# A change to a kernel

A Trainium2 kernel in Tile. Each change is traced through the code before it is run; then its result is given, and at the end why.

## The inputs

From the reference program:

~~~python
kernel_name = 'mk_conv_seq_d4_conv_nchw128_8b2629'
~~~

The reference program's inputs, by name, type and shape:

~~~text
x: float32 [4, 128, 64, 64]
L0_conv_Wq: float32 [128, 128]
L0_conv_bq: float32 [128]
L0_conv_Wk: float32 [128, 128]
L0_conv_bk: float32 [128]
L0_conv_Wv: float32 [128, 128]
L0_conv_bv: float32 [128]
L0_conv_gamma: float32 [1]
L1_conv_w_shift1: float32 [128, 128, 3, 3]
L1_conv_w_add1: float32 [128, 128, 3, 3]
L1_conv_bn1_gamma: float32 [128]
L1_conv_bn1_beta: float32 [128]
L1_conv_w_shift2: float32 [128, 128, 3, 3]
L1_conv_w_add2: float32 [128, 128, 3, 3]
L1_conv_bn2_gamma: float32 [128]
L1_conv_bn2_beta: float32 [128]
L2_conv_ln1_w: float32 [128]
L2_conv_ln2_w: float32 [128]
L2_conv_dw_w: float32 [64, 1, 3, 3]
L2_conv_dw_b: float32 [64]
L2_conv_qkvl_w: float32 [128, 64, 1, 1]
L2_conv_qkvl_b: float32 [128]
L2_conv_fc1_w: float32 [512, 128, 1, 1]
L2_conv_fc1_b: float32 [512]
L2_conv_pos_w: float32 [512, 1, 3, 3]
L2_conv_pos_b: float32 [512]
L2_conv_fc2_w: float32 [128, 512, 1, 1]
L2_conv_fc2_b: float32 [128]
L3_conv_illumination: float32 [2, 1, 32, 32]
L3_conv_gradient: float32 [2, 1, 32, 32]
L3_conv_illum_w: float32 [1, 129, 1, 1]
L3_conv_illum_b: float32 [1]
L3_conv_rms_w: float32 [128]
L3_conv_in_proj_w: float32 [512, 128]
L3_conv_conv_w: float32 [256, 1, 4]
L3_conv_conv_b: float32 [256]
L3_conv_x_proj_w: float32 [40, 256]
L3_conv_dt_proj_w: float32 [256, 8]
L3_conv_dt_proj_b: float32 [256]
L3_conv_A_log: float32 [256, 16]
L3_conv_A_b_log: float32 [256, 16]
L3_conv_D_param: float32 [256]
L3_conv_out_proj_w: float32 [128, 256]
L3_conv_ln_w: float32 [128]
L3_conv_ln_b: float32 [128]
L3_conv_alpha: float32 []
L3_conv_gamma: float32 []
~~~

## The kernel

This version passes the check below. Parts that the changes do not touch are left out, as marked.

~~~python
import math
from contextlib import ExitStack
from itertools import chain, islice
import concourse.bass as bass
import concourse.tile as tile
from concourse import mybir
from concourse._compat import with_exitstack
from concourse.masks import make_identity
F32 = mybir.dt.float32
BF16 = mybir.dt.bfloat16
U32 = mybir.dt.uint32
I32 = mybir.dt.int32
AF = mybir.ActivationFunctionType
ALU = mybir.AluOpType
AX = mybir.AxisListType
PSUM = bass.MemoryType.PSUM
DRAM = bass.MemoryType.DRAM
P = 128
# ... lines 19 to 24 left out
NB = N // BK
RB = BK // W
TAPS = 9
# ... lines 28 to 37 left out
    def __init__(self, nc, pool):
        self.pool = pool
        self.ident = pool.tile([P, P], F32, name="ident")
        make_identity(nc, self.ident)
        self.ones = pool.tile([P, P], F32, name="ones")
        nc.vector.memset(self.ones, 1.0)
        self.mean = pool.tile([P, P], F32, name="mean")
        nc.vector.memset(self.mean, 1.0 / P)
        self.eps = pool.tile([P, 1], F32, name="eps")
        nc.vector.memset(self.eps, 1e-5)
        self.one_col = pool.tile([P, 1], F32, name="one_col")
        nc.vector.memset(self.one_col, 1.0)
# ... lines 50 to 53 left out
        nc.scalar.activation(out, out, AF.Exp, scale=-0.5)
# ... lines 55 to 143 left out
                unit[u, "sum"] = sb.tile([P, BK], F32, tag="ssum", name=f"ssum{u}")
                nc.gpsimd.tensor_tensor(unit[u, "sum"], ets[u, 0], at, ALU.add)
            elif j > 1:
                nc.gpsimd.tensor_tensor(unit[u, "sum"], unit[u, "sum"], at, ALU.add)
# ... lines 148 to 155 left out
            nc.tensor.matmul(psm, cm.ones, unit[u, "sum"], start=True, stop=True)
# ... lines 157 to 169 left out
        for _ in keys_and_values(0):
# ... lines 171 to 173 left out
        units = B * NB
# ... lines 175 to 221 left out
        wqs = qp.tile([P, TAPS * P], F32, name=f"{tag}wqf")
# ... lines 223 to 225 left out
def thirds(tc, pool, x, name, bufs=2):
    nc, then = tc.nc, tc.keep_in_program_order
    parts = [pool.tile(x.shape, BF16, tag=f"third{i}", bufs=bufs, name=f"{name}_{i}") for i in range(3)]
    for i in range(2):
        then(nc.scalar.copy(parts[i], x))
        then(nc.vector.tensor_tensor(x if i == 0 else parts[2], x, parts[i], ALU.subtract))
    return parts
def shifted(tc, out, powers, parts, t):
    y, x = divmod(t, 3)
    for i, part in enumerate(parts):
        tc.keep_in_program_order(tc.nc.tensor.matmul(
            out, powers[:, t, :], part[:, y : y + RB, x : x + W],
            start=(t + i == 0), stop=(t == TAPS - 1 and i == 2),
        ))
# ... lines 240 to 242 left out
GROUPS = BK // P
TC = TAPS * P // 3
class Sparse:
    def __init__(self, tc, cm, ctx, w_add, tag, thirds=True):
        self.tc, self.cm, self.tag = tc, cm, tag
        self.raw = tc.keep_in_program_order
        nc = tc.nc
        cp = ctx.enter_context(tc.tile_pool(name=f"{tag}k", bufs=1))
# ... lines 251 to 263 left out
        nc.vector.tensor_reduce(self.high, self.wa, AX.X, ALU.max, negate=True)
        self.low = cp.tile([P, 1], F32, name=f"{tag}low")
        nc.vector.tensor_reduce(self.low, self.wa, AX.X, ALU.min, negate=True)
# ... lines 267 to 278 left out
        self.before = cp.tile([P, P], F32, name=f"{tag}before")
        nc.vector.tensor_scalar(self.before, self.place, self.lane, 1.0, ALU.subtract, ALU.is_gt)
        self.crowded = cp.tile([P, B * N // P], F32, name=f"{tag}crowded")
# ... lines 282 to 289 left out
        for h in range(0, P, W):
            for x in range(3):
                to, of = max(1 - x, 0), max(x - 1, 0)
# ... lines 293 to 327 left out
    def pools(self, ctx, r_bufs):
        def pool(name, bufs, **kw):
            return ctx.enter_context(self.tc.tile_pool(name=f"{self.tag}{name}", bufs=bufs, **kw))
        self.tp = pool("t", 1)
        self.kp = pool("q", 2)
# ... lines 333 to 337 left out
        self.ps_o = pool("po", 2, space=PSUM)
        self.ps_c = pool("pc", 1, space=PSUM)
# ... lines 340 to 342 left out
    def ranks(self, q, v):
        nc, then, u = self.tc.nc, self.tc.keep_in_program_order, f"{self.tag}{q}"
        shape = [P, BK]
# ... lines 346 to 359 left out
        nc, then, u = self.tc.nc, self.tc.keep_in_program_order, f"{self.tag}{q}"
# ... lines 361 to 367 left out
    def listed(self, q, v, near, counts):
        nc, then, u = self.tc.nc, self.tc.keep_in_program_order, f"{self.tag}{q}"
        small, data = [P, GROUPS], [P, GROUPS, TOP]
        def new(shape, name, dtype=F32):
# ... lines 372 to 378 left out
        count = new(small, "count")
        then(nc.vector.tensor_reduce(count, away.rearrange("p (j k) -> p j k", k=P), AX.X, ALU.add))
        then(nc.vector.tensor_scalar(count, count, 1.0 / FAR, float(P), ALU.mult, ALU.add))
        full = new(small, "full")
# ... lines 383 to 385 left out
        pb = self.ps_c.tile([P, 2, GROUPS], F32, tag="cv", name=f"pbase{u}")
        then(nc.tensor.matmul(pb[:, 0, :], self.before, full, start=True, stop=False, skip_group_check=True))
        then(nc.tensor.matmul(pb[:, 1, :], self.cm.ones, full, start=False, stop=True, skip_group_check=True))
        at, where = new(data, "at8"), new(data, "where", U32)
# ... lines 390 to 394 left out
        crowded = self.crowded[:, GROUPS * q : GROUPS * (q + 1)]
        then(nc.vector.tensor_scalar(crowded, pb[:, 1, :], float(P), None, ALU.is_gt))
        base = new(small, "base")
# ... lines 398 to 419 left out
        pl = self.ps_c.tile([P, GROUPS, FIELDS], F32, tag="cv", name=f"plist{u}")
# ... lines 421 to 427 left out
        for _ in range(AFTER):
            yield
        value, of = self.kp.tile(small, F32, tag="value", name=f"value{u}"), new([P, GROUPS, 2], "of")
# ... lines 431 to 435 left out
        hot = self.kp.tile([P, GROUPS, P], F32, tag="hotl", name=f"hotl{u}")
# ... lines 437 to 446 left out
    def slots(self, q, v, key, ranks, size, tag, bufs):
        nc, then, u = self.tc.nc, self.tc.keep_in_program_order, f"{self.tag}{q}"
        n, nw = len(ranks), BK // size
        hot = self.kp.tile([P, n, BK], F32, tag=f"hot{tag}", bufs=bufs, name=f"hot{tag}{u}")
        at = self.kp.tile([P, n, nw], F32, tag=f"at{tag}", bufs=bufs, name=f"at{tag}{u}")
        step = 2
        for l0 in range(0, n, step):
            m = min(step, n - l0)
            hp = self.kp.tile([P, step, BK], F32, tag="hp", bufs=1, name=f"hp{tag}{u}_{l0}")
# ... lines 456 to 466 left out
    def totals(self, q, v, below):
        nc, then, u = self.tc.nc, self.tc.keep_in_program_order, f"{self.tag}{q}"
        sp = self.tp.tile([P, BK], F32, tag="t0", name=f"sp{u}")
        then(nc.vector.scalar_tensor_tensor(sp, below, 1.0, v, ALU.subtract, ALU.mult))
        yield
        pt = self.ps_c.tile([P, GROUPS], F32, tag="cv", name=f"ptot{u}")
        for j in range(GROUPS):
            then(nc.tensor.matmul(
                pt[:, j : j + 1], sp[:, bass.ts(j, P)], self.cm.one_col, start=(j == 0), stop=(j == GROUPS - 1),
                skip_group_check=True,
            ))
        for _ in range(AFTER):
            yield
        total = self.kp.tile([P, GROUPS], F32, tag="total", name=f"total{u}")
        then(nc.vector.tensor_copy(total, pt))
        yield total
    def distance(self, on_act, at, name, weights=None):
        nc, then = self.tc.nc, self.raw
# ... lines 485 to 514 left out
        nc, then = self.tc.nc, self.tc.keep_in_program_order
        ts = self.op.tile([P, TAPS * P], F32, tag="ts", name=f"ts{self.tag}{name}")
# ... lines 517 to 526 left out
    def combine(self, b, n, ts):
        for t in range(TAPS):
# ... lines 529 to 531 left out
            for row, m in spans:
# ... lines 533 to 537 left out
                of = (row - r) * W
# ... lines 539 to 544 left out
def sparse_adder(tc, cm, sp, x_d, wqs, stats, counts, p_d, y_d, tag):
    nc = tc.nc
    then = tc.keep_in_program_order
    with ExitStack() as ctx:
# ... lines 549 to 552 left out
        def fetch(q):
            if q >= blocks:
                return None
            b, k = divmod(q, NB)
            t = xin_pool.tile([P, RB + 2, HP], F32, tag="xin", name=f"{tag}xin{q}")
            then(nc.gpsimd.memset(t[:, :, 0:HP:HP - 1], 0.0))
            if k == 0:
                then(nc.gpsimd.memset(t[:, 0, 1 : 1 + W], 0.0))
            if k == NB - 1:
                then(nc.gpsimd.memset(t[:, RB + 1, 1 : 1 + W], 0.0))
            lo, hi = max(RB * k - 1, 0), min(RB * (k + 1) + 1, H)
            at = lo - (RB * k - 1)
            nc.sync.dma_start(t[:, at : at + hi - lo, 1 : 1 + W], rows(x_d[b])[:, lo:hi, :])
            return t
        near_ranks = [float(l + 1) for l in range(S_NEAR)]
        xins, parts, ready = {q: fetch(q) for q in range(2)}, {}, {}
# ... lines 569 to 572 left out
        def convolved(q):
            xins[q + 2] = fetch(q + 2)
            here = parts.pop(q)
            b, k = divmod(q, NB)
            pc = sp.ps_c.tile([P, BK], F32, tag="cv", name=f"{tag}pc{q}")
            for t in range(TAPS):
                shifted(tc, pc, wqs, here, t)
                yield
            split(q + 1)
            yield
            for _ in range(AFTER):
                yield
            v = pp.tile([P, BK], F32, tag="p", name=f"{tag}p{q}")
            then(nc.vector.tensor_scalar(v, pc, -1.0, None, ALU.mult))
            nc.sync.dma_start(p_d[b, :, bass.ts(k, BK)], v)
            yield v
        def found(q):
# ... lines 590 to 595 left out
            got = []
# ... lines 597 to 605 left out
        def finished(b, k):
            kind = 0 if k == 0 else 2 if k == NB - 1 else 1
# ... lines 608 to 613 left out
        for _ in found(0):
            pass
        groups = blocks * GROUPS
        waiting = None
# ... lines 618 to 623 left out
        steps, due = iter(()), 0.0
        for m in range(groups):
            q, j = divmod(m, GROUPS)
            if j == 0:
                for _ in steps:
                    pass
                below, total, hot_n, at_n, value, lanes, hot_l = ready.pop(q)
                steps = found(q + 1) if q + 1 < blocks else iter(())
            def beside(of):
                nonlocal due
                for waits in list(ripe):
                    waits[0] -= 1
                    if waits[0] == 0:
                        finished(*waits[1:])
                        ripe.remove(waits)
                due += of * 88.0 / per
                while due >= 1.0:
                    due -= 1.0
                    next(steps, None)
# ... lines 643 to 645 left out
            for l in range(S_NEAR):
# ... lines 647 to 652 left out
                if l == 1 and waiting is not None:
# ... lines 654 to 657 left out
            waiting = (m, t, total[:, j : j + 1])
        combined(*waiting)
        for _, b, k in ripe:
            finished(b, k)
def sparse_rest(tc, cm, sp, left, stats, p_d, y_d, tag):
    nc = tc.nc
    F = 4
    with ExitStack() as ctx:
        bp = ctx.enter_context(tc.tile_pool(name=f"{tag}b", bufs=1))
        base = bp.tile([P, F], F32, name=f"{tag}base")
        for l in range(F):
            nc.vector.memset(base[:, l : l + 1], float(1 + l))
        with tc.For_i(0, left, F):
            with ExitStack() as inner_ctx:
# ... lines 672 to 674 left out
                for q in range(B * NB):
# ... lines 676 to 680 left out
                    of = sp.crowded[:, GROUPS * q : GROUPS * (q + 1)].unsqueeze(2).broadcast_to([P, GROUPS, P])
                    far4 = far.rearrange("p (j k) -> p j k", k=P)
                    nc.vector.tensor_tensor(far4, far4, of, ALU.mult)
                    *_, (hot, at) = sp.slots(f"r{q}", v, far, ranks, P, "f", 1)
                    for j in range(GROUPS):
                        m = GROUPS * q + j
                        t = sp.open_rows(f"r{m}")
                        for l in range(F):
                            r = sp.distance(l % 2 == 1, at[:, l, j : j + 1], f"r{m}_{l}")
                            sp.add_far(t, hot[:, l, bass.ts(j, P)], r, l == 0, l == F - 1)
                        n = m % (N // P)
                        sp.combine(b, n, sp.closed(t, f"r{m}", None))
                        for kk in sp.done(n):
                            y = sp.op.tile([P, BK], F32, tag="ev", name=f"{tag}y{b}_{kk}")
                            nc.sync.dma_start(y, y_d[b, :, bass.ts(kk, BK)])
                            nc.vector.tensor_tensor(y, y, sp.bank(b, kk), ALU.subtract)
                            nc.vector.bn_stats(stats[:, NB * b + kk, :], y)
                            nc.sync.dma_start(y_d[b, :, bass.ts(kk, BK)], y)
                nc.vector.tensor_scalar(base, base, float(F), None, ALU.add)
SPAN = N + P
PLAN = (
# ... lines 702 to 704 left out
    (10, ((25, 4), (24, 4), (21, 4), (18, 4), (14, 4), (10, 3), (2, 2), (2, 3), (0, 2), (0, 2))),
)
HELD = tuple(dense + len(packed) for dense, packed in PLAN)
MOST = max(HELD)
# ... lines 709 to 714 stand in the diff
    def __init__(self, rings):
        self.rings = rings
        self.start()
    def start(self):
        self.at = [0.0, 0.0]
        self.tensor = 0.0
        self.free = ([], [])
        self.made = []
# ... lines 723 to 738 left out
    def next(self):
        ends = []
        for e in range(2):
            ring, free = self.rings[e], self.free[e]
            nth = len(free) + sum(f == e for f in self.made) - ring
            late = free[nth] if nth >= 0 else 0.0
            ends.append(max(self.at[e], late) + self.MAKE[e])
        e = 1 if ends[1] < ends[0] else 0
        self.at[e] = ends[e]
        return e
    def used(self, e):
        self.made.append(e)
        self.tensor = max(self.tensor, self.at[e]) + self.USE
        if len(self.made) > 2:
            self.free[self.made.pop(0)].append(self.tensor)
class Paced:
    def __init__(self, tc, pace):
        self.of, self.pace = tc, pace
    def __getattr__(self, name):
        return getattr(self.of, name)
# ... lines 759 to 764 stand in the diff
        self.pace = Pace(RINGS)
        self.tc = Paced(tc, self.pace)
        nc = tc.nc
        self.rows_d, self.taps_d, self.every_d = rows_d, taps_d, every_d
        cp = ctx.enter_context(tc.tile_pool(name=f"{tag}z", bufs=1))
        self.ones = cp.tile([P, P], BF16, name=f"{tag}ones")
        nc.vector.memset(self.ones, 1.0)
# ... lines 772 to 777 left out
        self.line = cp.tile([P, BK], F32, name=f"{tag}line")
        nc.vector.memset(self.line, 1.0)
        self.level = cp.tile([P, 1], F32, name=f"{tag}level")
        nc.vector.tensor_scalar(self.level, self.lane, -1.0, float(P), ALU.mult, ALU.add)
        self.minus = cp.tile([P, 1], F32, name=f"{tag}minus")
        nc.vector.memset(self.minus, -1.0)
# ... lines 784 to 791 left out
        nc.gpsimd.iota(
            self.spot, [[1, 32]], base=0, channel_multiplier=0, allow_small_or_imprecise_dtypes=True
# ... lines 794 to 799 left out
        with tc.tile_pool(name=f"{tag}f", bufs=1) as fp:
# ... lines 801 to 804 left out
            for of in rows_d:
                nc.sync.dma_start(
                    of.rearrange("(r p) c -> p r c", p=P), far.unsqueeze(1).broadcast_to([P, SPAN // P, P])
                )
                nc.sync.dma_start(of[0:1, :], none)
    def pools(self, ctx):
        def pool(name, bufs, **kw):
            return ctx.enter_context(self.tc.tile_pool(name=f"{self.tag}{name}", bufs=bufs, **kw))
        self.bp = pool("b", 4)
        self.qp = pool("q", 1)
        self.xp = pool("x", 2)
        self.ap = pool("a", 2)
        self.kp = pool("k", 2)
        self.lp = pool("l", 1)
        self.hp = pool("h", 6)
        self.rp, self.rings = pool("r", 4), RINGS
        self.gp = pool("g", 4)
        self.op = pool("o", 2)
        self.ps_t = pool("pt", 5, space=PSUM)
        self.ps_o = pool("po", 2, space=PSUM)
        self.ps_c = pool("pc", 1, space=PSUM)
# ... lines 826 to 833 stand in the diff
        groups = N // P
        def fetch(k):
            t = self.xp.tile([P, RB + 2, HP], F32, tag="xin", name=f"xin{u}_{k}")
            then(nc.gpsimd.memset(t[:, :, 0:HP:HP - 1], 0.0))
            if k == 0:
                then(nc.gpsimd.memset(t[:, 0, 1 : 1 + W], 0.0))
            if k == NB - 1:
                then(nc.gpsimd.memset(t[:, RB + 1, 1 : 1 + W], 0.0))
            lo, hi = max(RB * k - 1, 0), min(RB * (k + 1) + 1, H)
            at = lo - (RB * k - 1)
# ... lines 844 to 850 stand in the diff
        classes, state = [], {"rank": None}
        def flagged(i, pc):
            v = self.ap.tile([P, BK], F32, tag="v", name=f"v{u}_{i}")
            then(nc.scalar.activation(v, pc, AF.Identity, scale=-1.0))
            flags = []
            for name, at, op in (("some", 0.0, ALU.not_equal), ("within", self.low, ALU.is_lt), ("over", self.high, ALU.is_le)):
                f = self.ap.tile([P, BK], BF16, tag=name, name=f"{name}{u}_{i}")
                if flags:
                    then(nc.vector.scalar_tensor_tensor(f, v, at, flags[0], op, ALU.mult))
                else:
# ... lines 861 to 882 stand in the diff
                rank, self.line, cls, 0.0 if i == 0 else state["rank"][:, BK - 1 : BK], ALU.mult, ALU.add
            ))
            state["rank"] = rank
# ... lines 886 to 944 stand in the diff
        then(nc.vector.tensor_copy(base, pb[:, 0:1]))
        whole = self.lp.tile([P, 1], I32, tag="a_whole", name=f"whole{u}")
        then(nc.vector.tensor_copy(whole, base))
        then(nc.vector.tensor_scalar(whole, whole, 127, None, ALU.bitwise_and))
        low = self.lp.tile([P, 1], F32, tag="a_low", name=f"low{u}")
        then(nc.vector.tensor_copy(low, whole))
# ... lines 951 to 957 stand in the diff
            then(nc.tensor.matmul(
# ... lines 959 to 968 stand in the diff
        then(nc.vector.tensor_copy(self.number[s], to))
        then(nc.vector.tensor_scalar(self.inside_held[s], to, float(HELD[s] * P - 1), None, ALU.min))
        away = self.lp.tile([P, groups], F32, tag="a_away", name=f"away{u}")
        then(nc.vector.tensor_scalar(away, to, 0.5, 1e6, ALU.is_lt, ALU.mult))
        target = self.qp.tile([P, groups], I32, tag="target", name=f"target{u}")
        then(nc.vector.tensor_tensor(target, to, away, ALU.add))
        yield
        key = f"rows{u}"
        for g in range(groups):
            i, j = divmod(g, groups // 4)
            ins = nc.gpsimd.indirect_dma_start(
                self.rows_d[s], bass.IndirectOffsetOnAxis(ap=target[:, g : g + 1], axis=0), turned[i][:, j, :], None,
                bounds_check=SPAN - 1, oob_is_err=False,
            )
            self.tc.declare_no_dep(ins.ins, group=key, reason="rows of their own")
            self.tc.add_to_no_dep_group(key, ins.ins)
            if g % 4 == 3:
# ... lines 986 to 1029 stand in the diff
        then(nc.vector.tensor_scalar(below, v, self.low, None, ALU.is_ge))
        dead = new([P, P], "dead")
        then(nc.vector.scalar_tensor_tensor(dead, v, self.high, below, ALU.is_le, ALU.max))
        yield
        masked = new([P, P], "masked")
        then(nc.vector.scalar_tensor_tensor(masked, dead, -FAR, v, ALU.mult, ALU.add))
        sp = new([P, P], "sp")
        then(nc.vector.scalar_tensor_tensor(sp, below, 0.5, v, ALU.subtract, ALU.mult))
        yield
        count = new([P, WINS], "count")
        then(nc.vector.tensor_reduce(count, dead.rearrange("p (w j) -> p w j", j=32), AX.X, ALU.add))
        then(nc.vector.tensor_scalar(count, count, -1.0, float(32 - slots), ALU.mult, ALU.add))
        then(nc.vector.tensor_scalar(count, count, 0.0, None, ALU.max))
# ... lines 1043 to 1053 stand in the diff
        for r in range(rounds):
            where = self.lp.tile([P, WINS, 8], U32, tag="where", name=f"where{u}_{r}")
            for w in range(WINS):
                part = masked[:, bass.ts(w, 32)]
                then(nc.vector.max(at[:, r, w, :], part))
                then(nc.vector.max_index(where[:, w, :], at[:, r, w, :], part))
                if r < rounds - 1:
                    then(nc.vector.match_replace(part, at[:, r, w, :], part, -FAR))
                yield
            then(nc.vector.tensor_copy(of[:, r], where))
# ... lines 1064 to 1073 stand in the diff
                hot = self.hp.tile([P, 8, WINS, 32], F32, tag="hot", name=f"hot{u}_{r}")
                then(nc.vector.tensor_tensor(
                    hot[:, :m], self.spot.unsqueeze(1).unsqueeze(1).broadcast_to([P, m, WINS, 32]),
                    of[:, r, :, :m].rearrange("p w l -> p l w").unsqueeze(3).broadcast_to([P, m, WINS, 32]),
                    ALU.is_equal,
                ))
                hots.append(hot)
                yield
        seats = new([P, WINS, kept + P], "seats", BF16)
        then(nc.vector.tensor_tensor(
            seats, self.seat[:, 32 - kept : 32 + P].unsqueeze(1).broadcast_to([P, WINS, kept + P]),
            base.unsqueeze(2).broadcast_to([P, WINS, kept + P]), ALU.is_equal,
        ))
        yield
        shape = [P, rounds, WINS, 8]
        valid = new(shape, "valid")
        then(nc.vector.tensor_scalar(valid, at, -FAR / 2, None, ALU.is_gt))
        val = new(shape, "val")
        then(nc.vector.tensor_tensor(val, at, valid, ALU.mult))
        yield
        what = new([*shape, FIELDS], "what", BF16)
        then(nc.vector.tensor_copy(what[..., 0], val))
        then(nc.vector.tensor_tensor(val, val, what[..., 0], ALU.subtract))
        yield
        then(nc.vector.tensor_copy(what[..., 1], val))
        then(nc.vector.tensor_tensor(what[..., 2], val, what[..., 1], ALU.subtract))
# ... lines 1100 to 1109 stand in the diff
            for l in range(kept):
                r, i = divmod(slots + l, 8)
                then(nc.tensor.matmul(
# ... lines 1113 to 1121 stand in the diff
        then(nc.vector.tensor_copy(meta, pl[:, :, 3:5]))
        self.taken = False
        lanes = self.kp.tile([P, WINS], I32, tag="lanes", name=f"lanes{u}")
        then(nc.vector.tensor_copy(lanes, meta[:, :, 1]))
        yield
        hot_l = self.kp.tile([P, WINS, 32], F32, tag="hotl", name=f"hotl{u}")
        then(nc.vector.tensor_tensor(
            hot_l, self.place[:, 0:32].unsqueeze(1).broadcast_to([P, WINS, 32]),
            meta[:, :, 0:1].broadcast_to([P, WINS, 32]), ALU.is_equal,
        ))
        got.extend((total, below, at, hots, value, lanes, hot_l))
    def sized(self, at, name, weights=None):
        on_act = self.pace.next()
        self.pace.used(on_act)
        return self.distance(on_act == 1, at, name, weights)
    def written(self, t, name, total, to):
        nc, then = self.tc.nc, self.tc.keep_in_program_order
        ts = self.op.tile([P, TAPS * P], F32, tag="ts", name=f"ts{self.tag}{name}")
        for y in range(3):
            if y:
                yield
            then(nc.scalar.activation(ts[:, bass.ts(y, TC)], t[y], AF.Identity, bias=total, scale=2.0))
# ... lines 1144 to 1162 left out
    def dense_unit(self, u, got, beside, after):
        v, total = got
# ... lines 1165 to 1173 left out
    def packed_unit(self, u, slots, got, beside, after):
        total, below, at, hots, value, lanes, hot_l = got
# ... lines 1176 to 1189 left out
        for g in range(4):
            d = self.sized(value[:, g : g + 1], f"{u}_l_{g}", weights[g])
            beside()
# ... lines 1193 to 1195 left out
        return t, total
    def outputs(self, s, number, taps_d, stats, y_d):
        nc, then = self.tc.nc, self.tc.keep_in_program_order
        groups = N // P
        def fetch(g):
            t = self.bp.tile([P, TAPS * P], F32, tag="big", name=f"tr{self.tag}{s}_{g}")
            nc.gpsimd.indirect_dma_start(
                t, None, taps_d, bass.IndirectOffsetOnAxis(ap=number[:, g : g + 1], axis=0)
            )
            return t
        def finished(b, k):
            kind = 0 if k == 0 else 2 if k == NB - 1 else 1
            o = self.op.tile([P, BK], F32, tag="ev", name=f"ev{self.tag}{b}_{k}")
            then(nc.vector.scalar_tensor_tensor(
                o, self.bank(b, k), -1.0, self.edge[:, kind].rearrange("p r w -> p (r w)"), ALU.mult, ALU.subtract
            ))
            then(nc.vector.bn_stats(stats[:, NB * b + k, :], o))
            nc.sync.dma_start(y_d[b, :, bass.ts(k, BK)], o)
        ahead = [fetch(g) for g in range(3)]
        due = []
# ... lines 1216 to 1225 stand in the diff
            yield
def sorted_adder(tc, cm, st, load, wqs, stats, y_d):
    nc = tc.nc
    with ExitStack() as ctx:
        st.pools(ctx)
        waiting = []
        def closed():
            if waiting and next(waiting[0], 1):
                waiting.pop()
        def kept(t, u, total, of_set, at):
            def to(ts):
                nc.sync.dma_start(st.taps_d[of_set][at : at + P, :], ts)
            return st.written(t, u, total, to)
        def opened(s):
            yield from st.arranged(s, wqs, load)
            arranged.add(s)
        arranged = set()
# ... lines 1243 to 1255 stand in the diff
        def prepared(item):
            s, g = item
            def rows(t):
                nc.sync.dma_start(t, st.rows_d[s][P * g : P * g + P, :])
            u = f"{s}_{g}"
            many, packed = PLAN[s]
            if g < many:
                return st.dense(u, rows, ready[item])
            slots, rounds = packed[g - many]
            at = s * MOST + 1 + g - many
            return st.packed(u, rows, slots, rounds, st.bad[:, at : at + 1], ready[item])
# ... lines 1267 to 1315 stand in the diff
                t, total = st.dense_unit(u, got, beside, closed)
            else:
                t, total = st.packed_unit(u, packed[g - many][0], got, beside, closed)
                at_work.pop(0)
            waiting.append(kept(t, u, total, s, P * g))
        st.tied()
        while waiting:
            closed()
        for _ in st.outputs(B - 1, st.inside_held[B - 1], st.taps_d[B - 1], stats, y_d):
            pass
def sorted_rest(tc, cm, st, again, stats, y_d):
    nc = tc.nc
    trips = SPAN // P
    with ExitStack() as ctx:
        bp = ctx.enter_context(tc.tile_pool(name="a2y", bufs=1))
        lanes = bp.tile([P, 1], I32, name="lanes_all")
        nc.vector.tensor_copy(lanes, st.lane)
        with tc.For_i(0, again, 1):
            with ExitStack() as inner_ctx:
                st.pools(inner_ctx)
                for s in range(B):
                    got = []
                    def rows(t):
# ... lines 1339 to 1343 left out
                    t, total = st.dense_unit(f"rest{s}", got, lambda: None, lambda: None)
# ... lines 1345 to 1372 left out
def layer1(ctx, tc, cm, w_shift1, w_add1, g1, b1, w_shift2, w_add2, g2, b2, x1d, p1d, y1d, y2d, rows_d, taps_d, every_d):
# ... lines 1374 to 1386 left out
    with ExitStack() as sparse_ctx:
        qp = sparse_ctx.enter_context(tc.tile_pool(name="a1w", bufs=1))
        wq1 = quantized(tc, qp, w_shift1, "a1")
        sp = Sparse(tc, cm, sparse_ctx, w_add1, "a1")
        sparse_adder(tc, cm, sp, x1d, wq1, stats1, counts, p1d, y1d, "a1")
        left = largest(tc, cm, lp, counts, "1", 1.0)
        sparse_rest(tc, cm, sp, nc.values_load(left, min_val=0, max_val=P), stats1, p1d, y1d, "a1r")
# ... lines 1394 to 1403 left out
    with ExitStack() as sorted_ctx:
        qp = sorted_ctx.enter_context(tc.tile_pool(name="a2w", bufs=1))
        wq2 = quantized(tc, qp, w_shift2, "a2")
        st = Sorted(tc, cm, sorted_ctx, w_add2, rows_d, taps_d, every_d, "a2")
        sorted_adder(tc, cm, st, normed, wq2, stats2, y2d)
        again = largest(tc, cm, lp, st.bad, "2", float(SPAN // P))
        sorted_rest(tc, cm, st, nc.values_load(again, min_val=0, max_val=SPAN // P), stats2, y2d)
# ... lines 1411 to 1414 left out
def together(main, beside, ratio):
    due = 0.0
    for _ in main:
# ... lines 1418 to 1421 left out
def layer2(tc, cm, xp, bn2, x1d, y2d, ln1, ln2, dw_w, dw_b, qkvl_w, qkvl_b, fc1_w, fc1_b, pos_w, pos_b, fc2_w, fc2_b):
# ... lines 1423 to 1425 left out
    then = tc.keep_in_program_order
    with ExitStack() as ctx:
        cp = ctx.enter_context(tc.tile_pool(name="l2c", bufs=1))
        big = ctx.enter_context(tc.tile_pool(name="l2b", bufs=1))
        sb = ctx.enter_context(tc.tile_pool(name="l2s", bufs=2))
        ps = ctx.enter_context(tc.tile_pool(name="l2p", bufs=3, space=PSUM))
        ps_a = ctx.enter_context(tc.tile_pool(name="l2a", bufs=1, space=PSUM))
        ps_f = ctx.enter_context(tc.tile_pool(name="l2f", bufs=1, space=PSUM))
        def load(shape, src, name, p0=0):
# ... lines 1435 to 1481 left out
        def residual(b, own=False):
# ... lines 1483 to 1500 left out
        def first_norm(b):
            hp = big.tile([P, HP, HP], F32, tag="hp", name=f"hp{b}")
# ... lines 1503 to 1510 left out
        def attention(b, ps_x, tag):
            x_all, hp = xp[b], hp_of.pop(b)
# ... lines 1513 to 1550 left out
            pt = ps_x.tile([P, 8, 64], F32, tag=tag, name=f"pt{b}")
# ... lines 1552 to 1581 left out
            st = sb.tile([P, 32], F32, tag="st", name=f"st{b}")
# ... lines 1583 to 1603 left out
        def feed_forward(b):
# ... lines 1605 to 1624 left out
            def on_tensor(half):
# ... lines 1626 to 1673 left out
            def convolution(half, c, side, per_tap, after):
                due = 0.0
# ... lines 1676 to 1687 left out
            for half in range(2):
# ... lines 1689 to 1694 left out
                dense = on_tensor(half)
# ... lines 1696 to 1721 left out
        def until(g, mark):
# ... lines 1723 to 1726 left out
        for _ in residual(0, own=True):
            pass
        cm.ln_and_exp(tc)
        for _ in first_norm(0):
# ... lines 1731 to 1733 left out
        for _ in second:
            pass
        ended = iter(())
        for b in range(B):
# ... lines 1738 to 1747 left out
            beside = attention(b + 1, ps_a, "at") if b < B - 1 else iter(())
# ... lines 1749 to 1753 left out
        for _ in ended:
            pass
def resized(tc, maps, mat, out):
    nc = tc.nc
    with tc.tile_pool(name="rz", bufs=1) as sb, tc.tile_pool(name="rzp", bufs=2, space=PSUM) as ps:
# ... lines 1759 to 1764 left out
            pr = ps.tile([P, 2, 32], F32, tag="pr", name=f"rz_p{r}")
# ... lines 1766 to 1784 left out
):
    nc = tc.nc
    then = tc.keep_in_program_order
    with ExitStack() as ctx:
        cp = ctx.enter_context(tc.tile_pool(name="l3c", bufs=1))
        big = ctx.enter_context(tc.tile_pool(name="l3b", bufs=1))
        sb = ctx.enter_context(tc.tile_pool(name="l3s", bufs=2))
        ps = ctx.enter_context(tc.tile_pool(name="l3p", bufs=8, space=PSUM))
# ... lines 1793 to 1952 left out
        for _ in split(0):
            pass
        cm.ln_and_exp(tc)
        for _ in norm(0):
# ... lines 1957 to 2043 left out
        tiles = [(b, c, i) for b in range(B) for c in range(2) for i in range(P // ND)]
        order = [(0, 0), (0, 1), (1, 0), (1, 1), (1, 1), (1, 0), (0, 1), (0, 0)]
        halves = [bass.ts(0, HL), bass.ts(1, HL)]
        st = {}
        by_image = {}
        then = tc.keep_in_program_order
# ... lines 2050 to 2188 left out
        last = len(tiles) - 1
# ... lines 2190 to 2205 left out
        steps = iter(())
# ... lines 2207 to 2296 left out
    cm = Common(nc, const)
# ... lines 2298 to 2303 left out
    with tc.tile_pool(name="xp", bufs=1) as xpool:
        xp = [xpool.tile([P, H, W], F32, name=f"x{b}") for b in range(B)]
# ... lines 2306 to 2399 left out
~~~

## The check

Each version is built for the chip and then run in the instruction-level simulator with its race detector on. The run must end, and the outputs must be finite and agree with the reference within bounds. A version can fail by a data race, a semaphore race, a deadlock, NaN or inf, wrong values, a read of memory that it has not written, or a refusal by the build. The simulator fills memory that was never written with NaN and refuses most reads of bytes that still belong to an earlier tile. Tile gives a tile its slot at its first write; tiles of one tag take their slots in the order in which the code first writes them, while other ready work may be reordered; a deadlock over slots is found when the kernel is built.

## Change 1, to the kernel above

~~~diff
--- before.py
+++ after.py
@@ -709,6 +709,8 @@
 WINS = P // 32
 LATE = 5
 RINGS = (6, 4)
+TENSOR = "tensor"
+BURST, HOLD, SWITCH = 24, 12, 0.8
 class Pace:
     MAKE = (0.78, 1.2)
     USE = 0.53
@@ -759,6 +761,22 @@
     def keep_in_program_order(self, inst):
         self.pace.charge(inst)
         return self.of.keep_in_program_order(inst)
+class Stream:
+    def __init__(self, work, item=None):
+        self.work, self.item = work, item
+        self.tensor, self.until, self.over = False, 0, False
+    def go(self, at):
+        was = self.tensor
+        token = next(self.work, StopIteration)
+        self.over = token is StopIteration
+        self.tensor = token is TENSOR
+        if was and not self.tensor:
+            self.until = at + HOLD
+    def step(self, at):
+        if self.over or self.tensor or at < self.until:
+            return False
+        self.go(at)
+        return True
 class Sorted(Sparse):
     def __init__(self, tc, cm, ctx, w_add, rows_d, taps_d, every_d, tag):
         super().__init__(tc, cm, ctx, w_add, tag, thirds=False)
@@ -826,8 +844,9 @@
         self.banks, self.begun = {}, set()
         self.taken = False
     def bank_c(self):
+        yield TENSOR
         while self.taken:
-            yield
+            yield TENSOR
         self.taken = True
     def arranged(self, s, wqs, load):
         nc, then, u = self.tc.nc, self.tc.keep_in_program_order, f"{self.tag}{s}"
@@ -844,7 +863,16 @@
             landed = load(s, lo, hi, t[:, at : at + hi - lo, 1 : 1 + W])
             def third():
                 landed()
-                return thirds(self.tc, self.xp, t, f"x3{u}_{k}", 1)
+                yield
+                parts = [
+                    self.xp.tile(t.shape, BF16, tag=f"third{i}", bufs=1, name=f"x3{u}_{k}_{i}") for i in range(3)
+                ]
+                for i in range(2):
+                    then(nc.scalar.copy(parts[i], t))
+                    yield
+                    then(nc.vector.tensor_tensor(t if i == 0 else parts[2], t, parts[i], ALU.subtract))
+                    yield
+                return parts
             return third
         order = self.qp.tile([P, groups], F32, tag="order", name=f"order{u}")
         turned = [self.bp.tile([P, groups // 4, P], F32, tag="big", name=f"turned{u}_{i}") for i in range(4)]
@@ -861,22 +889,19 @@
                     then(nc.vector.tensor_scalar(f, v, at, None, op))
                 flags.append(f)
             return v, flags
-        def counted(i, v, flags):
+        def key_of(i, flags):
             key = self.ps_o.tile([P, BK], F32, tag="out", name=f"key{u}_{i}")
             for j, (by, f) in enumerate(zip((self.ones, self.weight, self.unweight), flags)):
                 then(nc.tensor.matmul(key, by, f, start=(j == 0), stop=(j == 2)))
-            yield
-            for _ in range(LATE):
-                yield
+            return key
+        def classed(i, key):
             whole = self.ap.tile([P, BK], I32, tag="whole", bufs=1, name=f"whole{u}_{i}")
             then(nc.scalar.activation(whole, key, AF.Identity, bias=self.under))
             yield
-            turn = self.ps_o.tile([P, GROUPS, P], F32, tag="out", name=f"turn{u}_{i}")
-            for j in range(GROUPS):
-                then(nc.tensor.transpose(turn[:, j, :], v[:, bass.ts(j, P)], self.cm.ident))
             then(nc.vector.tensor_scalar(whole, whole, 8, None, ALU.logical_shift_right))
             cls = self.qp.tile([P, BK], BF16, tag=f"cls{i}", name=f"cls{u}_{i}")
             then(nc.vector.tensor_scalar(cls, whole, float(P), self.level, ALU.min, ALU.is_equal))
+            classes.append(cls)
             yield
             rank = self.ap.tile([P, BK], F32, tag="rank", name=f"rank{u}_{i}")
             then(nc.vector.tensor_tensor_scan(
@@ -886,59 +911,69 @@
             yield
             own = self.ap.tile([P, BK], F32, tag="own", bufs=1, name=f"own{u}_{i}")
             then(nc.vector.tensor_tensor(own, rank, cls, ALU.mult))
-            classes.append(cls)
-            for _ in range(LATE - 2):
-                yield
-            each = groups // 4 // GROUPS
-            then(nc.scalar.copy(turned[i // each][:, GROUPS * (i % each) : GROUPS * (i % each + 1), :], turn))
-            yield own
-        def placed(i, own):
+            return own
+        def turn_of(i, v):
+            turn = self.ps_o.tile([P, GROUPS, P], F32, tag="out", name=f"turn{u}_{i}")
+            for j in range(GROUPS):
+                then(nc.tensor.transpose(turn[:, j, :], v[:, bass.ts(j, P)], self.cm.ident))
+            return turn
+        def place_of(i, own):
             pr = self.ps_o.tile([P, GROUPS], F32, tag="out", name=f"pr{u}_{i}")
             for j in range(GROUPS):
                 then(nc.tensor.matmul(
                     pr[:, j : j + 1], own[:, bass.ts(j, P)], self.cm.one_col, start=(j == 0),
                     stop=(j == GROUPS - 1), skip_group_check=True,
                 ))
-            for _ in range(LATE):
-                yield
-            then(nc.vector.tensor_copy(order[:, GROUPS * i : GROUPS * (i + 1)], pr))
-            yield
-        ahead = [fetch(0)()]
-        last = None
+            return pr
+        each = groups // 4 // GROUPS
+        coming = fetch(0)
+        here = yield from coming()
+        v = flags = pc = None
         for i in range(NB + 1):
-            own = None
+            if i + 1 < NB:
+                coming = fetch(i + 1)
             if i < NB:
-                here = ahead.pop(0)
-                if i + 1 < NB:
-                    coming = fetch(i + 1)
                 pc = self.ps_o.tile([P, BK], F32, tag="out", name=f"pc{u}_{i}")
-            count = counted(i - 1, *last) if last else iter(())
-            for t in range(TAPS):
+            def convolved(y):
                 if i < NB:
-                    shifted(self.tc, pc, wqs, here, t)
-                    yield
-                if t >= 3:
-                    for _ in range(2):
-                        own = next(count, None) or own
-                        yield
-            for o in count:
-                own = o or own
+                    for t in range(3 * y, 3 * y + 3):
+                        shifted(self.tc, pc, wqs, here, t)
+            yield TENSOR
+            if i:
+                key = key_of(i - 1, flags)
+            convolved(0)
+            yield
+            if i:
+                own = yield from classed(i - 1, key)
+                yield TENSOR
+                turn = turn_of(i - 1, v)
+                convolved(1)
+                yield
+                then(nc.scalar.copy(turned[(i - 1) // each][:, GROUPS * ((i - 1) % each) : GROUPS * ((i - 1) % each + 1), :], turn))
+                yield TENSOR
+                pr = place_of(i - 1, own)
+                convolved(2)
+                yield
+                then(nc.vector.tensor_copy(order[:, GROUPS * (i - 1) : GROUPS * i], pr))
+            else:
+                yield TENSOR
+                convolved(1)
+                yield
+                yield TENSOR
+                convolved(2)
+                yield
+            if i < NB:
+                v, flags = flagged(i, pc)
                 yield
             if i + 1 < NB:
-                ahead.append(coming())
-            if i < NB:
-                last = i, *flagged(i, pc)
-                last = last[1:]
-            yield
-            if own is not None:
-                yield from placed(i - 1, own)
+                here = yield from coming()
         rank = state["rank"]
+        yield TENSOR
         pb = self.ps_o.tile([P, 2], F32, tag="out", name=f"pb{u}")
         total = rank[:, BK - 1 : BK]
         then(nc.tensor.matmul(pb[:, 0:1], self.before, total, start=True, stop=False, skip_group_check=True))
         then(nc.tensor.matmul(pb[:, 1:2], self.cm.ones, total, start=False, stop=True, skip_group_check=True))
-        for _ in range(LATE):
-            yield
+        yield
         bad = self.bad[:, s * MOST : s * MOST + 1]
         then(nc.vector.tensor_scalar(bad, pb[:, 1:2], float(HELD[s] * P - 1), None, ALU.is_gt))
         base = self.lp.tile([P, 1], F32, tag="a_base", name=f"base{u}")
@@ -951,7 +986,7 @@
         two = self.lp.tile([P, 2], BF16, tag="a_two", name=f"two{u}")
         then(nc.vector.tensor_tensor(two[:, 0:1], base, low, ALU.subtract))
         then(nc.vector.tensor_copy(two[:, 1:2], low))
-        yield
+        yield TENSOR
         pd = self.ps_o.tile([P, groups, 2], F32, tag="out", name=f"pd{u}")
         for g in range(groups):
             i, j = divmod(g, GROUPS)
@@ -959,10 +994,7 @@
                 pd[:, g, :], classes[i][:, bass.ts(j, P)], two, start=(g == 0), stop=(g == groups - 1),
                 skip_group_check=True,
             ))
-            if j == GROUPS - 1:
-                yield
-        for _ in range(LATE):
-            yield
+        yield
         to = self.lp.tile([P, groups], F32, tag="a_to", name=f"to{u}")
         then(nc.vector.tensor_reduce(to, pd, AX.X, ALU.add))
         then(nc.vector.tensor_tensor(to, to, order, ALU.add))
@@ -986,44 +1018,31 @@
                 yield
     def loaded(self, u, rows):
         nc, then = self.tc.nc, self.tc.keep_in_program_order
-        t = self.ap.tile([P, P], F32, tag="lr", name=f"lr{u}")
+        t = self.ap.tile([P, P], F32, tag="lr", bufs=3, name=f"lr{u}")
         rows(t)
-        yield
-        yield
+        for _ in range(LATE):
+            yield
         yield from self.bank_c()
         pv = self.ps_c.tile([P, P], F32, tag="cv", name=f"pv{u}")
         then(nc.tensor.transpose(pv, t, self.cm.ident))
-        for _ in range(LATE):
-            yield
+        yield
         v = self.kp.tile([P, P], F32, tag="vc", bufs=4, name=f"vc{u}")
         then(nc.scalar.copy(v, pv))
         self.taken = False
-        yield v
-    def summed(self, u, of, by, scale):
+        return t, v
+    def dense(self, u, rows, got):
         nc, then = self.tc.nc, self.tc.keep_in_program_order
-        yield from self.bank_c()
-        pt = self.ps_c.tile([P, 1], F32, tag="cv", name=f"pt{u}")
-        then(nc.tensor.matmul(pt, of, by, start=True, stop=True))
-        for _ in range(LATE):
-            yield
+        t, v = yield from self.loaded(u, rows)
         total = self.kp.tile([P, 1], F32, tag="total", bufs=6, name=f"total{u}")
-        then(nc.vector.tensor_scalar(total, pt, scale, None, ALU.mult))
-        self.taken = False
-        yield total
-    def dense(self, u, rows, got):
-        for v in self.loaded(u, rows):
-            if v is None:
-                yield
-        for total in self.summed(u, v, self.minus, 1.0):
-            if total is None:
-                yield
+        then(nc.vector.tensor_reduce(total, t, AX.X, ALU.add))
+        then(nc.vector.tensor_scalar(total, total, -1.0, None, ALU.mult))
         got.extend((v, total))
+        yield
     def packed(self, u, rows, slots, rounds, bad, got):
         nc, then = self.tc.nc, self.tc.keep_in_program_order
         kept = 8 * rounds - slots
-        for v in self.loaded(u, rows):
-            if v is None:
-                yield
+        _, v = yield from self.loaded(u, rows)
+        yield
         def new(shape, name, dtype=F32):
             return self.lp.tile(shape, dtype, tag=name, name=f"{name}{u}")
         below = self.kp.tile([P, P], F32, tag="below", name=f"below{u}")
@@ -1043,11 +1062,16 @@
         full = new([P, WINS], "full")
         then(nc.vector.tensor_scalar(full, count, float(kept), 1000.0, ALU.is_gt, ALU.mult))
         then(nc.vector.tensor_tensor(full, full, count, ALU.add))
-        yield
         yield from self.bank_c()
-        pb = self.ps_c.tile([P, 2, WINS], F32, tag="cv", name=f"pbase{u}")
-        then(nc.tensor.matmul(pb[:, 0, :], self.before, full, start=True, stop=False, skip_group_check=True))
-        then(nc.tensor.matmul(pb[:, 1, :], self.cm.ones, full, start=False, stop=True, skip_group_check=True))
+        pb = self.ps_c.tile([P, 2 * WINS + 1], F32, tag="cv", name=f"pbase{u}")
+        then(nc.tensor.matmul(pb[:, 0:WINS], self.before, full, start=True, stop=False, skip_group_check=True))
+        then(nc.tensor.matmul(
+            pb[:, WINS : 2 * WINS], self.cm.ones, full, start=False, stop=False, skip_group_check=True
+        ))
+        then(nc.tensor.matmul(
+            pb[:, 2 * WINS : 2 * WINS + 1], sp, self.cm.one_col, start=False, stop=True, skip_group_check=True
+        ))
+        yield
         at = self.kp.tile([P, rounds, WINS, 8], F32, tag="at", name=f"at{u}")
         of = new([P, rounds, WINS, 8], "of")
         hots = []
@@ -1064,10 +1088,12 @@
             yield
             if r == 0:
                 crowded = new([P, WINS], "crowded")
-                then(nc.vector.tensor_scalar(crowded, pb[:, 1, :], float(P), None, ALU.is_gt))
+                then(nc.vector.tensor_scalar(crowded, pb[:, WINS : 2 * WINS], float(P), None, ALU.is_gt))
                 then(nc.vector.tensor_reduce(bad, crowded, AX.X, ALU.max))
                 base = new([P, WINS], "base")
-                then(nc.vector.scalar_tensor_tensor(base, crowded, 1000.0, pb[:, 0, :], ALU.mult, ALU.add))
+                then(nc.vector.scalar_tensor_tensor(base, crowded, 1000.0, pb[:, 0:WINS], ALU.mult, ALU.add))
+                total = self.kp.tile([P, 1], F32, tag="total", bufs=6, name=f"total{u}")
+                then(nc.vector.tensor_scalar(total, pb[:, 2 * WINS : 2 * WINS + 1], 2.0, None, ALU.mult))
                 self.taken = False
             if 8 * r < slots:
                 m = min(8, slots - 8 * r)
@@ -1100,10 +1126,6 @@
         yield
         then(nc.vector.scalar_tensor_tensor(what[..., 3], of, 1.0, valid, ALU.add, ALU.mult))
         then(nc.vector.tensor_scalar(what[..., 4], valid, self.lane, None, ALU.mult))
-        yield
-        for total in self.summed(u, sp, self.cm.one_col, 2.0):
-            if total is None:
-                yield
         yield from self.bank_c()
         pl = self.ps_c.tile([P, WINS, FIELDS], F32, tag="cv", name=f"plist{u}")
         for w in range(WINS):
@@ -1113,9 +1135,7 @@
                     pl[:, w, :], seats[:, w, kept - l : kept - l + P], what[:, r, w, i, :],
                     start=(w + l == 0), stop=(w == WINS - 1 and l == kept - 1), skip_group_check=True,
                 ))
-            yield
-        for _ in range(LATE):
-            yield
+        yield
         value = self.kp.tile([P, WINS], F32, tag="value", name=f"value{u}")
         then(nc.vector.tensor_reduce(value, pl[:, :, 0:3], AX.X, ALU.add))
         meta = new([P, WINS, 2], "meta")
@@ -1216,10 +1236,13 @@
         for g in range(groups):
             b, n = s, g
             ts = ahead.pop(0)
+            if g == 0:
+                for _ in range(2 * BURST):
+                    yield
+            yield TENSOR
             self.combine(b, n, ts)
             if g + 3 < groups:
                 ahead.append(fetch(g + 3))
-            yield
             yield
             for k in self.done(n):
                 finished(b, k)
@@ -1243,13 +1266,10 @@
         for _ in opened(0):
             pass
         items = []
-        units = {}
         for s, (many, packed) in enumerate(PLAN):
-            start = len(items)
             for i in range(len(packed)):
                 lo, hi = many * i // len(packed), many * (i + 1) // len(packed)
                 items += [(s, g) for g in (*range(lo, hi), many + (i * 7) % len(packed))]
-            units[s] = 4 * sum(32 if g < many else packed[g - many][0] + 1 for _, g in items[start:])
         def is_dense(item):
             return item[1] < PLAN[item[0]][0]
         ready = {item: [] for item in items}
@@ -1267,49 +1287,50 @@
         packs = [item for item in items if not is_dense(item)]
         solid = [item for item in items if is_dense(item)]
         at_work, nexts = [], []
-        side = iter(())
-        due = {"side": 0.0, "pack": 0.0, "next": 0.0}
+        side = Stream(iter(()))
+        made = 0
         def begin():
             if packs and len(at_work) < 2 and packs[0][0] in arranged:
-                at_work.append((packs[0], prepared(packs.pop(0))))
+                at_work.append(Stream(prepared(packs[0]), packs.pop(0)))
             if solid and not nexts and solid[0][0] in arranged:
-                nexts.append((solid[0], prepared(solid.pop(0))))
-        def step(of):
-            for item, work in of:
-                if not ready[item]:
-                    next(work, None)
-                    return
+                nexts.append(Stream(prepared(solid[0]), solid.pop(0)))
+        def burst():
+            before = st.pace.tensor
+            for stream in (*at_work, *nexts, side):
+                if stream.tensor:
+                    stream.go(made)
+            if st.pace.tensor > before:
+                st.pace.tensor += SWITCH
+        def beside():
+            nonlocal made
+            made += 1
+            if made % BURST == 0:
+                burst()
+                return
+            begin()
+            side.step(made)
+            for stream in (*nexts, *at_work):
+                if stream.step(made):
+                    break
         for at, item in enumerate(items):
             s, g = item
             many, packed = PLAN[s]
             if at == 0 or items[at - 1][0] != s:
-                for _ in side:
+                for _ in side.work:
                     pass
-                streams, steps = [], 0
+                streams = []
                 if s + 1 < B:
                     streams.append(opened(s + 1))
-                    steps += 8 * (25 + 3 * LATE) + 30
                 if s > 0:
                     streams.append(st.outputs(s - 1, st.inside_held[s - 1], st.taps_d[s - 1], stats, y_d))
-                    steps += 32 * 3
-                side = chain(*streams)
+                side = Stream(chain(*streams))
             begin()
             while not ready[item]:
-                step(at_work)
-                step(nexts)
+                for stream in (*at_work, *nexts):
+                    stream.go(made)
             if is_dense(item):
                 nexts.clear()
                 begin()
-            def beside():
-                for kind, rate in (("side", 1.05 * steps / units[s]), ("pack", 48.0 * len(packed) / units[s]), ("next", 0.25)):
-                    due[kind] += rate
-                    while due[kind] >= 1.0:
-                        due[kind] -= 1.0
-                        if kind == "side":
-                            next(side, None)
-                        else:
-                            begin()
-                            step(at_work if kind == "pack" else nexts)
             u = f"{s}_{g}"
             got = ready[item]
             if is_dense(item):
~~~

### Trace

1. Hunks in order.
- Constants `BURST, HOLD, SWITCH = 24, 12, 0.8`, and a Python class `Stream`.
- `bank_c` now yields `TENSOR`, guarding the one `cv` slot of `ps_c`.
- `third()` becomes a generator over tags `third0..2`.
- `arranged` is reordered over `ps_o` tag `out` (2 slots): `pc`, `key`, `turn`, `pr`, `pb`, `pd`.
- `loaded`: `lr` goes from 2 to 3 slots, and it returns `t, v`.
- `dense`: total by `tensor_reduce` of `t`; `summed` is removed.
- `packed`: `pb` becomes `[P, 2*WINS+1]`, with `total` read from it in round 0.
- `outputs`: `2 * BURST` yields at `g == 0`, then `yield TENSOR` per group.
- `sorted_adder`: fractional rates replaced by `burst()` and `step()`.

2. `Stream`, constants, `third()`. No device memory is named by the first two. In `third()`, `copy(parts[0], t)`, the subtract into `t`, `copy(parts[1], t)` and the subtract into `parts[2]` keep their order. The next `thirds` are made after the `convolved(2)` that reads the old ones. Closed.

3. `out` slots. With two slots, can `pr` need a third? First writes for i=0: `pc0`. For i=1: `key0`, `pc1`, `turn0`, `pr0`. `flagged(0, pc)` reads `pc0` before `key0`. `classed` reads `key0` before `turn0`; the ACT copy reads `turn0` before `pr0`; `order` receives `pr0` before `flagged(1, pc)`. At most two are live. The middle trip i=4 repeats this, and the last (i=NB) has no `pc`. `pb` and `pd` follow alone. Slots come from a free pool, so `turn` taking the slot of `key` is sound. `opened` and `outputs` are chained, so their `ps_o` uses do not interleave.

4. Dense total. The old matmul gave -sum over k of v[k,m], with v = t transposed. The new reduce of row m of `t`, times -1, is the same number. `lr` has at most three users (two packed, one dense) and three slots. The growth is 512 B per partition.

5. `pb`. Columns 0..3, 4..7 and 8 of one bank. Only the first matmul has `start=True`. The Trainium skill's PSUM page says a start clears the bits of the whole bank over the written quadrants and a later matmul without it overwrites where the bit is clear. All three write 128 partitions at disjoint columns, so column 8 is a plain write. `sp` is written before it, and the DVE reads of `pb` come before `self.taken = False`. `total` has at most five users (two packed, current, next dense, waiting) against six slots. Closed.

6. Interleaving of two packed streams over the one-slot pool `lp`. Can B write `masked` while A still needs it? The old `step` returned after the first unready item; the new loop breaks only if a stream stepped. A at its second `TENSOR` has `masked` live. At a burst A comes first and takes `cv`, so B stays in `loaded`. After A's hold, A steps in every round before B may. Example: A gets `pb` at 24, resumes at 36, frees `cv` at about 41. B transposes at 48, and steps only after A's four rounds end near 60 and A waits for `pl` near 66. B writes `masked` after A's last read of it. This ordering closes for stepped work; the forced `while not ready[item]` loop starts with one packed stream only.

7. Pool `h`, tag `hot`, `self.hp = pool("h", 6)`, unchanged. Each packed item makes one tile per round with `8 * r < slots`: 25 gives 4, 24 and 18 give 3, 14 gives 2, 2 gives 1, 0 gives 0. The tiles live until the unit's matmuls, and two items may be prepared at once. How far ahead can the second get?

8. Order from `(i * 7) % 10` in the printed row: 0, 7, 4, 1, 8, 5, 2, 9, 6, 3. Hot counts: 4, 1, 2, 3, 0, 2, 3, 0, 1, 3. Adjacent sums within the row: 5, 3, 5, 3, 2, 5, 3, 1, 4. All fit six. Across a set boundary, the last item (18 slots, 3 tiles) is followed by the first of the next set (25 slots, 4 tiles): seven. Rows 702 to 704 are left out, so the preceding set's last count is not certain; the printed row's shape suggests it.

9. Does the new schedule reach the seventh tile early? The next set is arranged by then: about 29 `TENSOR` points at 24 calls is about 700, while the old `units` formula gives about 1800 calls per set. When item 6 is popped, `begin()` adds item 0 of the next set. Item 3, begun a dense unit earlier, is by then ready or nearly so. One dense unit then supplies 128 calls. Item 0 loads by about 12, transposes by about 36, issues `pb` by about 60, resumes by about 72 and writes its fourth `hot` near 97. Item 3's unit has not been emitted.

10. The fourth `hot` is a DVE `tensor_tensor` in program order. Its slot frees only after item 3's matmuls, whose distances come partly from later DVE instructions. DVE would wait on itself through PE. The old rate, `48.0 * len(packed) / units[s]`, gave about 48 steps per item against roughly 55 needed by an item of 25 slots, so the second item likely did not run far ahead.

11. `outputs(B-2)` in the last set. `ahead = [fetch(g) ...]` precedes the new yields, and `side.step(made)` runs at the first `beside()`. The old rate waited about 18 calls. The last unit of set B-2 is still in `waiting`, and its store to `taps_d` comes only after several `closed()` calls. The lines calling `after` are left out; if they follow the first `beside()`, the gather reads rows not yet stored. A possible second fault, met only when run.

12. Weighing. Arithmetic, `out`, `cv`, `lr`, `total` and `masked` hold. The stronger suspicion is six `hot` slots against seven tiles at a set boundary, found at build; it rests partly on unseen rows of `PLAN`. The early gather ranks second. The forecast is a deadlock over slots.

Verdict before the run: it deadlocks (chance of passing: 32 in 100).

### Result

The version deadlocked.

~~~text
DeadlockException: Deadlock detected!
Tile lr3_2_77030 (needed by I-77031, InstDMACopy from kernel.py::1279) is waiting for a slot of tag 'lr' of pool 'a2a' (bufs=3); all of that tag's slots are held by lr3_0_74428, lr3_17_75547, lr3_1_75513.
Tile hot3_10_3_74188 (needed by I-74189, InstTensorTensor from kernel.py::1101) is waiting for a slot of tag 'hot' of pool 'a2h' (bufs=6); all of that tag's slots are held by hot2_14_0_73093, hot2_14_1_73139, hot2_14_2_73199, hot3_10_0_74049, hot3_10_1_74095, hot3_10_2_74146.
Tile ra22_9_24_3_74241 (needed by I-74242, InstActivation from kernel.py::490) is waiting for a slot of tag 'r1' of pool 'a2r' (bufs=4); all of that tag's slots are held by ra22_9_23_0_74193, ra22_9_23_2_74209, ra22_9_23_3_74217, ra22_9_24_1_74231.
If the tiles on a line above must be live at the same time, raise bufs= for their tag or give some of them another tag.
  line 2417, in kernel: with tile.TileContext(nc) as tc:
~~~

## Trying a fix

Steps 8 to 10 found it: hot2_14_0 to _2 plus hot3_10_0 to _2 fill six slots; hot3_10_3 is the seventh while unit 2_9 is still being emitted. A gate in begin() must budget hots, sparing SBUF. Step 11's early gather is mended too.

~~~diff
--- before.py
+++ after.py
@@ -711,4 +711,5 @@
 RINGS = (6, 4)
 TENSOR = "tensor"
+HOTS = 6
 BURST, HOLD, SWITCH = 24, 12, 0.8
 class Pace:
@@ -835,5 +836,5 @@
         self.kp = pool("k", 2)
         self.lp = pool("l", 1)
-        self.hp = pool("h", 6)
+        self.hp = pool("h", HOTS)
         self.rp, self.rings = pool("r", 4), RINGS
         self.gp = pool("g", 4)
@@ -1232,4 +1233,6 @@
             then(nc.vector.bn_stats(stats[:, NB * b + k, :], o))
             nc.sync.dma_start(y_d[b, :, bass.ts(k, BK)], o)
+        for _ in range(BURST):
+            yield
         ahead = [fetch(g) for g in range(3)]
         due = []
@@ -1290,6 +1293,12 @@
         side = Stream(iter(()))
         made = 0
+        def hots_of(item):
+            s, g = item
+            many, packed = PLAN[s]
+            return (packed[g - many][0] + 7) // 8
+        def fits(item):
+            return sum(hots_of(stream.item) for stream in at_work) + hots_of(item) <= HOTS
         def begin():
-            if packs and len(at_work) < 2 and packs[0][0] in arranged:
+            if packs and len(at_work) < 2 and packs[0][0] in arranged and fits(packs[0]):
                 at_work.append(Stream(prepared(packs[0]), packs.pop(0)))
             if solid and not nexts and solid[0][0] in arranged:
~~~

Items in at_work now never own more than six hot tiles, and an empty list always admits the next one, so nothing starves. Item 3_10 starts after unit 2_14, beside 3_17; about 128 calls of one dense unit should carry it past its rounds. If they do not, the forced loop could let 3_17 claim masked early. The gathers now wait 24 side steps, likely enough for the last store. No memory is added. Unseen PLAN rows and unit lines keep some doubt. Chance of passing: 60 in 100.

The patched version passed the check.

The pass fits the slot shortage. The `fits` gate cures it for the check by starting a packed stream only when six slots hold all its `hot` tiles together with those of the packed stream already at work. It gives up the overlap of `3_10` with the last units of set 2; a seventh slot would keep it, if space allows. The wait before the gathers guesses at left-out lines, and no run tested it alone. The patched version was not run on a chip.

## Why change 1 failed

The rule is that a tile waits for a free slot of its tag, while kept program order stops later work of the same engine from passing it; code and message give it. The `lr` and `r1` lines are likely consequences.

Before the change, the rate `48.0 * len(packed) / units[s]` and `step`, which advanced only the first unready item, likely kept the fourth `hot` behind the packed unit that ends the set.

On a chip. The build stops while the instructions are being ordered, so no program exists and nothing reaches a chip.

The trace in hindsight. The forecast of a deadlock over slots was right, and steps 7 to 10 decided it. The last clause of step 6 is false: `begin()` runs directly before `while not ready[item]` and fills `at_work` up to two, so after the first item the forced loop can start with two packed streams. The gate of the patched version does not rule that out where both items fit.

Steps 8 and 10 rested on left-out lines; the message settles that the last packed item of set 2 had three tiles. Step 6's "closes for stepped work" was only a worked example. The pass shows no fault there under the check, but does not prove every order of the streams.

Step 11's early gather was never tested: the failing build stopped before any run, and the patched version waits `BURST` side steps before its gathers. Its pass does not show whether that wait was needed.

To carry over. When a change lets preparation run further ahead, add up the tiles of each tag that two consecutive items hold together, across the boundary between sets too, and compare the sum with `bufs` where the write is kept in program order ahead of the work that frees the slots.
